# A change to a kernel

A Trainium2 kernel in raw Bass. Each change is traced through the code before it is run; then its result is given, and at the end why.

## The inputs

The reference program's inputs, by name, type and shape:

~~~text
x: float32 [16, 256, 512]
ctx_2048: float32 [16, 256, 512]
L0_attn_W_Q: float32 [16, 512, 128]
L0_attn_W_K: float32 [16, 512, 128]
L0_attn_W_V: float32 [16, 512, 128]
L0_attn_W_O: float32 [16, 128, 512]
L0_attn_b_Q: float32 [16, 128]
L0_attn_b_K: float32 [16, 128]
L0_attn_b_V: float32 [16, 128]
L0_attn_b_O: float32 [512]
L0_xattn_Wh: float32 [4, 128, 128]
L0_xattn_wg_w: float32 [512, 512]
L0_xattn_wo_w: float32 [512, 512]
L0_xattn_gn_gamma: float32 [512]
L0_xattn_gn_beta: float32 [512]
L0_ffn_w1: float32 [1408, 512]
L0_ffn_w2: float32 [1408, 512]
L0_ffn_w3: float32 [512, 1408]
~~~

## The kernel

This version passes the check below. Parts that the changes do not touch are left out, as marked.

~~~python
from contextlib import ExitStack
import concourse.bass as bass
from concourse import mybir
F32 = mybir.dt.float32
F32R = mybir.dt.float32r
ACT = mybir.ActivationFunctionType
ALU = mybir.AluOpType
AX_X = mybir.AxisListType.X
P = 128
BATCH, SEQ, DIM = 16, 256, 512
HEADS, DH = 16, 128
CH = DIM // P
TPB = SEQ // P
# ... lines 14 to 18 left out
KEYS = P + SEQ
# ... lines 20 to 22 left out
XH = DIM // DH
# ... lines 24 to 26 left out
ABS_COLS = DIM * FF // P // (GROUPS * BATCH)
# ... lines 28 to 31 left out
def after(events):
    return events + 1
class Batch:
    def __init__(self, c, it=0, hg=0):
# ... lines 36 to 38 left out
        self.index = 2 * it + c
        at = c if isinstance(it, int) else None
        self.first, self.second, self.last = (at == 0), (at == 1), (at == BATCH - 1)
        self.all = BATCH * hg + self.index
        self.start = isinstance(self.all, int) and self.all < 2
        self.end = self.last and isinstance(hg, int) and hg == GROUPS - 1
    def next(self):
        return Batch(0, 0, self.hg + 1) if self.last else Batch(self.c + 1, self.it, self.hg)
    def prev(self):
        return Batch(BATCH - 1, 0, self.hg - 1) if self.first else Batch(self.c - 1, self.it, self.hg)
def over_batches(eng, body):
    body(Batch(0))
    with eng.Fori(0, (BATCH - 2) // 2) as it:
        body(Batch(1, it))
        body(Batch(2, it))
    body(Batch(BATCH - 1))
# ... lines 55 to 77 left out
def decoder_kernel(nc, t, out):
    with ExitStack() as ctx:
        def sb(name, shape, dt=F32, scope=ctx):
            return scope.enter_context(nc.sbuf_tensor(name, shape, dt))
        def sem(name):
            return ctx.enter_context(nc.semaphore(name))
# ... lines 84 to 86 left out
        acc = sb("acc", [P, TILES, DIM])
        ident = sb("ident", [P, P])
        mask = sb("mask", [P, SEQ])
        bias_all = sb("bias_all", [P, GROUPS * 3 * GH])
        bo_rows = sb("bo_rows", [P, DIM])
# ... lines 92 to 99 left out
        phase_a = ExitStack()
# ... lines 101 to 103 left out
        x_raw = sb("x_raw", [P, 2, CH * SEQ], F32, phase_a)
        x_hi = sb("x_hi", [P, 2, CH, SEQ], F32R, phase_a)
        x_lo = sb("x_lo", [P, 2, CH, SEQ], F32R, phase_a)
        q_hi = sb("q_hi", [P, SEQ], F32R, phase_a)
        q_lo = sb("q_lo", [P, SEQ], F32R, phase_a)
        k_hi = sb("k_hi", [P, SEQ], F32R, phase_a)
        k_lo = sb("k_lo", [P, SEQ], F32R, phase_a)
        v_hi = sb("v_hi", [P, 2, TPB, GH * DH], F32R, phase_a)
        v_lo = sb("v_lo", [P, 2, TPB, GH * DH], F32R, phase_a)
        z_hi = sb("z_hi", [P, 2, GH, SEQ], F32R, phase_a)
        z_lo = sb("z_lo", [P, 2, GH, SEQ], F32R, phase_a)
        probs = sb("probs", [P, KEYS], F32, phase_a)
        pt_hi = sb("pt_hi", [P, KEYS], F32R, phase_a)
        pt_lo = sb("pt_lo", [P, KEYS], F32R, phase_a)
        negmax = sb("negmax", [P, TPB], F32, phase_a)
        rowsum = sb("rowsum", [P, TPB], F32, phase_a)
        inv = sb("inv", [P, TPB], F32, phase_a)
        w_abs = sb("w_abs", [P, 2, 3 * ABS_COLS], F32, phase_a)
        phase_a.close()
        cross = ExitStack()
        ctx_raw = sb("ctx_raw", [P, 2, CH * SEQ], F32, cross)
        ctx_hi = sb("ctx_hi", [P, 2, CH, SEQ], F32R, cross)
        ctx_lo = sb("ctx_lo", [P, 2, CH, SEQ], F32R, cross)
        xn = sb("xn", [P, 2, TPB, DIM], F32, cross)
        xt_hi = sb("xt_hi", [P, 2, CH, SEQ], F32R, cross)
        xt_lo = sb("xt_lo", [P, 2, CH, SEQ], F32R, cross)
        a_hi = sb("a_hi", [P, XH, KEYS], F32R, cross)
        a_lo = sb("a_lo", [P, XH, KEYS], F32R, cross)
        ones_r = sb("ones_r", [P, P], F32R, cross)
        wh_hi = sb("wh_hi", [P, XH, DH], F32R, cross)
        wh_lo = sb("wh_lo", [P, XH, DH], F32R, cross)
        cross_1 = ExitStack()
        wtot = sb("wtot", [P, 3], F32, cross_1)
        zeros = sb("zeros", [P, P], F32, cross_1)
        power_all = sb("power_all", [P, TILES, 1], F32, cross_1)
        wx_raw = sb("wx_raw", [P, 2, XH * DH], F32, cross_1)
        decay = sb("decay", [P, XH, KEYS], F32, cross_1)
        a_raw = sb("a_raw", [P, XH, KEYS], F32, cross_1)
        g_hi = sb("g_hi", [P, XH, DH], F32R, cross_1)
        g_lo = sb("g_lo", [P, XH, DH], F32R, cross_1)
        xq_hi = sb("xq_hi", [P, 2, XH, SEQ], F32R, cross_1)
# ... lines 145 to 161 stand in the diff
        f_raw = sb("f_raw", [P, RING, 512], F32, ffn)
        f_neg = sb("f_neg", [P, 2, 512], F32, ffn)
        f_w = sb("f_w", [P, 3 * FC, 512], F32R, ffn)
        xn2 = sb("xn2", [P, 2, TPB, DIM], F32, ffn)
        xt2_hi = sb("xt2_hi", [P, 2, CH, SEQ], F32R, ffn)
        xt2_lo = sb("xt2_lo", [P, 2, CH, SEQ], F32R, ffn)
        sig = sb("sig", [P, 2, 512], F32, ffn)
        hid = sb("hid", [P, 2, 512], F32, ffn)
        hid_hi = sb("hid_hi", [P, 2, 512], F32R, ffn)
        hid_lo = sb("hid_lo", [P, 2, 512], F32R, ffn)
        y3 = sb("y3", [P, 4, DIM], F32, ffn)
        ffn.close()
        def bias_of(b, kind, h):
            column = (b.hg * 3 + kind) * GH + h
            return bias_all[:, column:column + 1] if isinstance(column, int) else bias_all[:, bass.ds(column, 1)]
        UNIT_V, UNIT_QK, UNIT_O = 0, 4, 12
        def unit_qk(kind, h):
            return UNIT_QK + 2 * h + kind
        s_const = sem("s_const")
        s_primed = sem("s_primed")
        s_wdma = [sem(f"s_wdma{i}") for i in range(RING)]
        s_xdma = [sem(f"s_xdma{i}") for i in range(2)]
        s_accin = [sem(f"s_accin{i}") for i in range(2)]
        progress = (s_bias, s_whi, s_wlo, s_x, s_q, s_k, s_v, s_o, s_scores, s_pt, s_z,
         s_qhi, s_khi, s_vhi, s_exp, s_pthi, s_zhi,
         s_max, s_qlo, s_klo, s_vlo, s_inv, s_norm, s_ptlo, s_zlo, s_acc, s_xhi) = tuple(
            sem(n) for n in
            "s_bias s_whi s_wlo s_x s_q s_k s_v s_o s_scores s_pt s_z "
            "s_qhi s_khi s_vhi s_exp s_pthi s_zhi "
# ... lines 191 to 197 stand in the diff
                 "s_g s_ghi s_glo s_whsplit s_wh s_araw s_ahi s_alo s_back s_xv s_xvhi s_xvlo s_xo s_gate s_relu "
                 "s_yc s_ys s_wy s_wyt s_wythi s_wytlo s_xout s_res s_gohi s_golo s_abs s_ones "
                 "s_tot s_totps s_thr s_neg s_fw s_up s_sig s_hid s_hhi s_hlo s_down s_y3 s_y3n s_yout").split()
        (s_bo, s_bn, s_aggr, s_var, s_rdev, s_mean, s_xn, s_xt, s_xthi, s_xtlo, s_ctxhi, s_ctxlo, s_xq, s_xqhi, s_xqlo, s_xs,
         s_g, s_ghi, s_glo, s_whsplit, s_wh, s_araw, s_ahi, s_alo, s_back, s_xv, s_xvhi, s_xvlo, s_xo, s_gate,
         s_relu, s_yc, s_ys, s_wy, s_wyt, s_wythi, s_wytlo, s_xout, s_res, s_gohi, s_golo, s_abs, s_ones,
         s_tot, s_totps, s_thr, s_neg, s_fw, s_up, s_sig, s_hid, s_hhi, s_hlo, s_down, s_y3, s_y3n,
         s_yout) = later = tuple(sem(n) for n in names)
        block = ctx.enter_context(nc.Block())
        @block.sync
        def _(sp):
            def load_w(hg, u):
                if not (isinstance(hg, int) and hg * UNITS + u < RING):
                    sp.wait_ge(s_wlo, after(hg * UNITS + u - RING + 1))
                sp.dma_start(w_raw[:, u % RING, :], pick(t["w_attn"].rearrange("u p n -> p u n"), hg * UNITS + u)
                             ).then_inc(s_wdma[u % RING], 16)
            def load_abs(b):
                if not b.start:
                    sp.wait_ge(s_abs, after(b.all - 1))
                sp.dma_start(w_abs[:, b.slot, :], pick(t["w_abs"].rearrange("b p n -> p b n"), b.all)
                             ).then_inc(s_absdma[b.slot], 16)
            def load_residual(b):
                if not b.start:
                    sp.wait_ge(s_accin[b.slot], 16 * b.half)
                sp.dma_start(pick(acc, TPB * b.index, TPB), pick(t["x"], TPB * b.index, TPB)
                             ).then_inc(s_accin[b.slot], 16)
            def load_x(b, residual):
                if not b.start:
                    sp.wait_ge(s_x, after(b.all - 1))
                sp.dma_start(x_raw[:, b.slot, :], pick(t["xT"].rearrange("b p n -> p b n"), b.index)
# ... lines 228 to 230 left out
            def inner_x(hg, residual):
                with sp.Fori(0, (BATCH - 2) // 2) as it:
# ... lines 233 to 240 left out
                load_x(Batch(1, 0, hg + 1), False)
                for u in range(RING, UNITS):
                    load_w(hg + 1, u)
                load_abs(Batch(1, 0, hg + 1))
            load_x(Batch(0), False)
            for u in range(2):
                load_w(0, u)
            for dst, src in ((bias_all, "biases"), (ident, "identity"), (mask, "causal"), (bo_rows, "b_o")):
                sp.dma_start(dst[:, :], t[src]).then_inc(s_const, 16)
                if src == "biases":
                    load_w(0, 2)
                    load_w(0, 3)
            load_residual(Batch(0))
            sp.wait_ge(s_primed, 2)
            for u in range(RING, UNITS):
                load_w(0, u)
                if u == 9:
                    load_x(Batch(1), True)
            load_abs(Batch(0))
            load_abs(Batch(1))
            inner_x(0, True)
            ahead(0)
            with sp.Fori(1, GROUPS - 1) as hg:
                inner_x(hg, False)
                ahead(hg)
            inner_x(GROUPS - 1, False)
            sp.wait_ge(s_acc, after(GROUPS * TILES))
            for dst, src in ((wx_raw, "w_head"), (decay, "decay")):
                sp.dma_start(dst[:, :, :], t[src]).then_inc(s_const2, 16)
            def load_ctx(n, b):
                if not isinstance(n, int) or n >= 2:
# ... lines 272 to 287 stand in the diff
            sp.wait_ge(s_res, after(TILES))
            for u in range(3 * FC):
                if u >= RING:
                    sp.wait_ge(s_fw, after(u - RING + 1))
                sp.dma_start(f_raw[:, u % RING, :], t["w_ffn"][u, :, :]).then_inc(s_fdma[u % RING], 16)
            def store(p):
                for k in range(4):
                    sp.wait_ge(s_y3n, after(4 * p + k + 1))
                    sp.dma_start(pick(out, 4 * p + k), y3[:, k, :]).then_inc(s_yout, 16)
            with sp.Fori(0, PAIRS) as p:
                store(p)
            sp.wait_ge(s_yout, after(16 * TILES))
        @block.gpsimd
        def _(pool):
            for group in progress, later:
                for s in group:
                    pool.sem_inc(s, 1)
                pool.sem_inc(s_primed, 1)
            def split_x(b):
                pool.wait_ge(s_xdma[b.slot], (PAIRS * b.hg + b.half + 1) * 16)
                if not b.start:
                    pool.wait_ge(s_k, after(GH * (b.all - 1)))
                hi = x_hi[:, b.slot, :, :].rearrange("p c n -> p (c n)")
                pool.nop(nofuse=True)
                nc.gpsimd.tensor_copy(hi, x_raw[:, b.slot, :]).then_inc(s_xhi, 1)
                pool.wait_ge(s_xhi, after(b.all + 1))
                nc.gpsimd.tensor_tensor(out=x_lo[:, b.slot, :, :].rearrange("p c n -> p (c n)"),
                                        in0=x_raw[:, b.slot, :], in1=hi.bitcast(F32),
                                        op=ALU.subtract).then_inc(s_x, 1)
            def add_bo(b):
                pool.wait_ge(s_accin[b.slot], 16 * (b.half + 1))
                for tt in range(TPB):
                    a = pick(acc, TPB * b.index + tt)
                    nc.gpsimd.tensor_tensor(out=a, in0=a, in1=bo_rows[:, :], op=ALU.add).then_inc(s_bo, 1)
            def group_0(b):
                if b.first:
                    pool.wait_ge(s_const, 64)
                    pool.wait_ge(s_x, after(1))
                add_bo(b)
                if not b.last:
                    split_x(b.next())
            over_batches(pool, group_0)
            with pool.Fori(1, GROUPS) as hg:
                split_x(Batch(0, 0, hg))
                with pool.Fori(0, (BATCH - 2) // 2) as it:
                    split_x(Batch(1, it, hg))
                    split_x(Batch(2, it, hg))
                split_x(Batch(BATCH - 1, 0, hg))
            pool.wait_ge(s_acc, after(GROUPS * TILES))
            for constant, value in ((power_all[:, :, :], -0.5), (power[:, :, :], -0.5),
                                    (ones_r[:, :].bitcast(F32), 1.0), (zeros[:, :], 0.0)):
                nc.gpsimd.memset(constant, value).then_inc(s_ones, 1)
            def inverse_root(n, k, count, out_ap):
                pool.wait_ge(s_var, after(n + 1))
                nc.gpsimd.tensor_tensor(out=out_ap, in0=variance[:, k:k + count, :], in1=power[:, 0:count, :],
                                        op=ALU.pow).then_inc(s_rdev, 1)
            def stat_column(which, tile, count, column):
                st = stats[which][:, tile:tile + count, :] if isinstance(tile, int) else \
                    stats[which][:, bass.ds(tile, count), :]
                return st[:, :, column:column + 1]
            def ctx_split(n, b):
                pool.wait_ge(s_ctxhi, after(n + 1))
                nc.gpsimd.tensor_tensor(out=ctx_lo[:, b.slot, :, :].rearrange("p c n -> p (c n)"),
# ... lines 351 to 363 stand in the diff
                    inverse_root(n + k, 2 + k % 2, 1, rdev[:, k % 2:k % 2 + 1, :])
                    if more and k < 2:
                        ctx_split(2 * p + BATCH + 2 + k, Batch(2 + k, p))
                for k in range(4):
                    inverse_root(n + 4 + k, k % 2, 1, stat_column(1, 4 * p + k, 1, 1))
            with pool.Fori(0, PAIRS - 1) as p:
                pass_2(p, True)
            pass_2(PAIRS - 1, False)
            with pool.Fori(0, PAIRS) as p:
                for k in range(0, 4, 2):
                    inverse_root(1 + 2 * TILES + 2 * p + k // 2, k, 2, rdev[:, k:k + 2, :])
        @block.tensor
        def _(pe):
            def mm3(out_ap, left, right, first, last):
                (lh, ll), (rh, rl) = left, right
                pe.matmul(out_ap, lh, rh, start=first, stop=False, skip_group_check=True)
                pe.matmul(out_ap, lh, rl, start=False, stop=False, skip_group_check=True)
                return pe.matmul(out_ap, ll, rh, start=False, stop=last, skip_group_check=True)
            def project(ps, kind, h, b, done):
                u = unit_qk(kind, h)
                for c in range(CH):
                    w = [x[:, u, c * DH:(c + 1) * DH] for x in (w_hi, w_lo)]
                    x = [x[:, b.slot, c, :] for x in (x_hi, x_lo)]
                    mm = mm3(ps[:, 0:SEQ], w, x, c == 0, c == CH - 1)
                mm.then_inc(done, 1)
            def queries_keys(b, h, part):
                if b.first:
                    pe.wait_ge(s_wlo, after(b.hg * UNITS + unit_qk(part, h) + 1))
                if h == 0 and part == 0:
                    pe.wait_ge(s_x, after(b.all + 1))
                project(ps_k if part else ps_q, part, h, b, s_k if part else s_q)
            def values(b, tt, part):
# ... lines 396 to 399 left out
                for c in HALVES[part]:
                    if b.first:
# ... lines 402 to 404 left out
                    mm = mm3(ps_v[:, :], x, w, c == 0, c == CH - 1)
# ... lines 406 to 421 left out
            def mix(b, h):
# ... lines 423 to 427 left out
                for kt in range(TPB):
                    v = [x[:, b.slot, kt, h * DH:(h + 1) * DH] for x in (v_hi, v_lo)]
                    p = [x[:, 0:SEQ] if kt == 0 else x[:, SEQ:KEYS] for x in (pt_hi, pt_lo)]
                    mm = mm3(ps_z[:, kt * P:SEQ], v, p, kt == 0, kt == TPB - 1)
                mm.then_inc(s_z, 1)
            def outputs(b, tt, part):
# ... lines 434 to 437 left out
                for h in HALVES[part]:
                    if b.first:
# ... lines 440 to 451 left out
            def attend(b):
                for h in range(GH):
# ... lines 454 to 458 left out
                    for part in range(2):
                        if h < TPB and not (b.start and b.first):
# ... lines 461 to 470 left out
            def transpose_rows(rows, slot, base):
                for c in range(CH):
                    for tt in range(TPB):
                        mm = pe.transpose(bank[base + c // 2][:, c % 2 * SEQ + tt * P:c % 2 * SEQ + (tt + 1) * P],
# ... lines 475 to 477 left out
            pe.wait_ge(s_const2, 32)
            for h in range(XH):
# ... lines 480 to 486 left out
            def cross_rows(b):
                pe.wait_ge(s_xn, after(b.index + 1))
                pe.wait_ge(s_xtlo, after(b.index))
                transpose_rows(xn, b.slot, 0)
            def cross_queries(b):
                pe.wait_ge(s_xtlo, after(b.index + 1))
                pe.wait_ge(s_xqlo, after(b.index))
                for h in range(XH):
                    g = [x[:, h, :] for x in (g_hi, g_lo)]
                    x = [x[:, b.slot, h, :] for x in (xt_hi, xt_lo)]
                    mm = mm3(bank[2 + h // 2][:, h % 2 * SEQ:(h % 2 + 1) * SEQ], g, x, True, True)
                mm.then_inc(s_xq, 1)
            def cross_scores(b):
                pe.wait_ge(s_xqlo, after(b.index + 1))
                pe.wait_ge(s_ctxlo, after(b.index + 1))
                for h in range(XH):
                    for kt in range(TPB):
                        c = [x[:, b.slot, h, kt * P:(kt + 1) * P] for x in (ctx_hi, ctx_lo)]
                        q = [x[:, b.slot, h, kt * P:SEQ] for x in (xq_hi, xq_lo)]
                        mm = mm3(bank[4 + h][:, kt * SEQ:kt * SEQ + SEQ - kt * P], c, q, False, b.last)
                mm.then_inc(s_xs, 1)
            cross_rows(Batch(0))
            for h in range(XH):
# ... lines 510 to 512 left out
            def pass_1(b):
                if not b.last:
                    cross_rows(b.next())
                cross_queries(b)
                if not b.first:
                    cross_scores(b.prev())
            over_batches_1(pe, pass_1)
            def cross_values(p, j, tt):
                pe.wait_ge(s_ctxlo, after(2 * p + BATCH + j + 1))
                for h in range(XH):
# ... lines 523 to 529 left out
            def cross_mix(p, st):
                for h in range(XH):
# ... lines 532 to 535 left out
                    if st == 1:
                        a = [x[:, h, SEQ:KEYS] for x in (a_hi, a_lo)]
# ... lines 538 to 543 left out
            def gate_rows(p, k, parts=range(2)):
# ... lines 545 to 549 left out
                for c in [c for part in parts for c in HALVES[part]]:
                    x = [x[:, k // 2, c, k % 2 * P:(k % 2 + 1) * P] for x in (xt_hi, xt_lo)]
                    mm = mm3(bank[0], x, [x[:, 0, c, :] for x in (wgo_hi, wgo_lo)], c == 0, c == CH - 1)
                if parts[-1] == 1:
                    mm.then_inc(s_gate, 1)
            def turn_wy(p, k):
                pe.wait_ge(s_wy, after(4 * p + k + 1))
                for c in range(CH):
                    mm = pe.transpose(bank[2 + k % 2][:, c * P:(c + 1) * P], gate[:, k, c * P:(c + 1) * P],
                                      ident[:, :])
                mm.then_inc(s_wyt, 1)
            def cross_output(p, k):
# ... lines 562 to 564 left out
                elif k:
                    pe.wait_ge(s_res, after(4 * p + k - 1))
                for c in range(CH):
                    mm = mm3(bank[1 - k % 2], [x[:, k % 2, c, :] for x in (wyt_hi, wyt_lo)],
                             [x[:, 1, c, :] for x in (wgo_hi, wgo_lo)], c == 0, c == CH - 1)
# ... lines 570 to 584 left out
            pe.wait_ge(s_golo, after(1))
            def pass_2(p, more):
# ... lines 587 to 610 left out
                pe.wait_ge(s_golo, after(2))
# ... lines 612 to 627 left out
            def up(p, f, first):
                if first:
# ... lines 630 to 634 left out
                for m in range(2):
                    for c in range(CH):
                        w = f_w[:, 3 * f + m, c * P:(c + 1) * P]
                        for i, x in enumerate((xt2_hi, xt2_lo)):
                            mm = pe.matmul(bank[f % 2 * 2 + m].rearrange("p (j n) -> p j n", j=2), w, x[:, :, c, :],
                                           start=(c == 0 and i == 0), stop=(c == CH - 1 and i == 1),
                                           skip_group_check=True)
                mm.then_inc(s_up, 1)
            def down(p, f, first):
                if first:
# ... lines 645 to 657 left out
            def pass_3(p, first, more):
                for f in range(FC):
                    up(p, f, first)
# ... lines 661 to 663 left out
                    if f >= 1:
                        down(p, f - 1, first)
# ... lines 666 to 668 left out
                down(p, FC - 1, first)
# ... lines 670 to 675 left out
        def _(act):
            def split_w(hg, u):
                act.wait_ge(s_wdma[u % RING], (hg * (UNITS // RING) + u // RING + 1) * 16)
                if not isinstance(hg, int) or hg:
                    if u >= UNIT_O:
                        act.wait_ge(s_o, after(hg * TILES))
                    elif UNIT_V <= u < UNIT_V + CH:
# ... lines 683 to 685 left out
                nc.scalar.copy(w_hi[:, u, :], w_raw[:, u % RING, :]).then_inc(s_whi, 1)
            def qk_hi(b, h, part):
# ... lines 688 to 690 left out
                nc.scalar.activation((k_hi if part else q_hi)[:, :], (ps_k if part else ps_q)[:, 0:SEQ],
                                     ACT.Identity, bias=bias_of(b, part, h)
                                     ).then_inc(s_khi if part else s_qhi, 1)
            def v_split(b, tt):
                act.wait_ge(s_v, after(TPB * b.all + tt + 1))
                nc.scalar.copy(v_hi[:, b.slot, tt, :], ps_v[:, :]).then_inc(s_vhi, 1)
# ... lines 697 to 703 left out
            def pt_split(b, h):
                n = GH * b.all + h
                act.wait_ge(s_pt, after(n + 1))
                nc.scalar.copy(pt_hi[:, :], ps_pt[:, 0:KEYS]).then_inc(s_pthi, 1)
            def z_split(b, h):
# ... lines 709 to 711 left out
                nc.scalar.activation(z_hi[:, b.slot, h, :], ps_z[:, 0:SEQ], ACT.Identity,
# ... lines 713 to 721 left out
            nc.scalar.copy(x_hi[:, 0, :, :].rearrange("p c n -> p (c n)"), x_raw[:, 0, :]).then_inc(s_xhi, 1)
# ... lines 723 to 732 left out
            def attend(b):
                for h in range(GH):
# ... lines 735 to 740 left out
                    for u in SPLIT_FIRST[h] if b.first else ():
                        split_w(b.hg, u)
                    for u in SPLIT_LAST[h] if b.last and not b.end else ():
# ... lines 744 to 746 left out
                    z_split(b, h)
                    if h == 1:
                        sum_abs(b)
            over_groups(act, attend)
            act.wait_ge(s_acc, after(GROUPS * TILES))
            act.wait_ge(s_const2, 32)
            def ctx_split(n, b):
                act.wait_ge(s_ctxdma[b.slot], (n // 2 + 1) * 16 if isinstance(n, int) else
                            (b.half + 1) * 16 if n is b.index else (b.half + 1 + PAIRS) * 16)
                nc.scalar.copy(ctx_hi[:, b.slot, :, :].rearrange("p c n -> p (c n)"), ctx_raw[:, b.slot, :]
                               ).then_inc(s_ctxhi, 1)
            def split_banks(hi, base, done):
                nc.scalar.copy(hi, psum[:, base:base + 2, :]).then_inc(done, 1)
            def xt_split(n, slot, base):
                act.wait_ge(s_xt, after(n + 1))
                split_banks(xt_hi[:, slot, :, :].rearrange("p (a c) n -> p a (c n)", a=2), base, s_xthi)
            def xq_split(b):
                act.wait_ge(s_xq, after(b.index + 1))
                if not b.start:
                    act.wait_ge(s_xs, after(b.index - 1))
                split_banks(xq_hi[:, b.slot, :, :].rearrange("p (a h) n -> p a (h n)", a=2), 2, s_xqhi)
            act.wait_ge(s_g, after(1))
            nc.scalar.copy(g_hi[:, :, :].rearrange("p h e -> p (h e)"), bank[2]).then_inc(s_ghi, 1)
            nc.scalar.copy(wh_hi[:, :, :].rearrange("p h e -> p (h e)"), wx_raw[:, 0, :]).then_inc(s_whsplit, 1)
            xt_split(0, 0, 0)
            def pass_1(b):
                if not b.start:
                    act.wait_ge(s_xs, after(b.index - 1))
                ctx_split(b.index, b)
                if not b.last:
                    if not b.first:
# ... lines 778 to 783 stand in the diff
            act.wait_ge(s_xq, after(BATCH - 1))
            xt_split(BATCH, 0, 0)
            act.wait_ge(s_xs, after(BATCH))
            ctx_split(BATCH + 1, Batch(1))
            act.wait_ge(s_araw, after(3))
            nc.scalar.copy(a_hi[:, :, :], a_raw[:, :, :]).then_inc(s_ahi, 1)
            def xv_split(p, j, tt):
                act.wait_ge(s_xv, after(4 * p + 2 * j + tt + 1))
                act.wait_ge(s_xo, after(2 * p))
                nc.scalar.copy(xv_hi[:, tt, :, j, :], bank[2 + tt].rearrange("p (h e) -> p h e", h=XH)
                               ).then_inc(s_xvhi, 1)
            def keep_rows(n, rows, j, p):
                act.wait_ge(s_xn, after(n + 1))
                nc.scalar.copy(pick(acc, 4 * p + 2 * j, TPB), rows[:, j, :, :]).then_inc(s_back, 1)
# ... lines 798 to 804 stand in the diff
                act.wait_ge(s_xout, after(4 * p + k - 1) if k else after(4 * p))
                nc.scalar.copy(wyt_hi[:, k % 2, :, :].rearrange("p c n -> p (c n)"), bank[2 + k % 2]
                               ).then_inc(s_wythi, 1)
            for tt in range(TPB):
                xv_split(0, 0, tt)
# ... lines 810 to 821 stand in the diff
                        act.wait_ge(s_xv, after(4 * p + 2 * j + 2))
                        ctx_split(2 * p + BATCH + 2 + j, Batch(2 + j, p))
                relu(p, 0)
                if more:
                    xv_split(p + 1, 0, 0)
                    xv_split(p + 1, 0, 1)
                relu(p, 1)
                if more:
                    xt_split(2 * p + BATCH + 2, 0, 2)
                    keep_rows(2 * p + BATCH + 2, xn, 0, p + 1)
                relu(p, 2)
                if more:
                    xv_split(p + 1, 1, 0)
                    xv_split(p + 1, 1, 1)
                wyt_split(p, 0)
                relu(p, 3)
                for k in range(1, 4):
                    wyt_split(p, k)
                if more:
                    xt_split(2 * p + BATCH + 3, 1, 2)
                    keep_rows(2 * p + BATCH + 3, xn, 1, p + 1)
            with act.Fori(0, PAIRS - 1) as p:
                pass_2(p, True)
            pass_2(PAIRS - 1, False)
            def xt2_split(p, j):
                act.wait_ge(s_xt, after(2 * p + 2 * BATCH + j + 1))
                split_banks(xt2_hi[:, j, :, :].rearrange("p (a c) n -> p a (c n)", a=2), 2 - 2 * j, s_xthi)
            def hidden(p, f):
                n = FC * p + f
                act.wait_ge(s_up, after(n + 1))
                act.wait_ge(s_hid, after(n - min(f, 1)))
# ... lines 853 to 855 left out
                nc.scalar.copy(hid_hi[:, f % 2, :], hid[:, f % 2, :]).then_inc(s_hhi, 1)
# ... lines 857 to 871 left out
        def _(dve):
            def split_w(hg, u):
                dve.wait_ge(s_whi, after(hg * UNITS + u + 1))
                nc.vector.tensor_tensor(out=w_lo[:, u, :], in0=w_raw[:, u % RING, :],
                                        in1=w_hi[:, u, :].bitcast(F32), op=ALU.subtract).then_inc(s_wlo, 1)
            def low(out_ap, ps, bias_ap, hi_ap, done):
                nc.vector.scalar_tensor_tensor(out=out_ap, in0=ps, scalar=bias_ap, in1=hi_ap.bitcast(F32),
                                               op0=ALU.add, op1=ALU.subtract).then_inc(done, 1)
            def qk_lo(b, h, part):
                n = GH * b.all + h
                dve.wait_ge(s_khi if part else s_qhi, after(n + 1))
                low((k_lo if part else q_lo)[:, :], (ps_k if part else ps_q)[:, 0:SEQ], bias_of(b, part, h),
                    (k_hi if part else q_hi)[:, :], s_klo if part else s_qlo)
            def v_split(b, tt):
                dve.wait_ge(s_vhi, after(TPB * b.all + tt + 1))
                nc.vector.tensor_tensor(out=v_lo[:, b.slot, tt, :], in0=ps_v[:, :],
                                        in1=v_hi[:, b.slot, tt, :].bitcast(F32),
                                        op=ALU.subtract).then_inc(s_vlo, 1)
            def row_max(b, h):
# ... lines 891 to 893 left out
                for qt in range(TPB):
                    s = ps_s[:, qt * P:qt * P + (qt + 1) * P]
                    nc.vector.tensor_tensor_reduce(s, s, mask[:, SEQ - (qt + 1) * P:SEQ], -SCALE, 3e38,
# ... lines 897 to 905 left out
            def pt_split(b, h):
                n = GH * b.all + h
                dve.wait_ge(s_pthi, after(n + 1))
                nc.vector.tensor_tensor(out=pt_lo[:, :], in0=ps_pt[:, 0:KEYS], in1=pt_hi[:, :].bitcast(F32),
                                        op=ALU.subtract).then_inc(s_ptlo, 1)
            def z_split(b, h):
                n = GH * b.all + h
                dve.wait_ge(s_zhi, after(n + 1))
                low(z_lo[:, b.slot, h, :], ps_z[:, 0:SEQ], bias_of(b, 2, h), z_hi[:, b.slot, h, :], s_zlo)
            def add_output(b, tt):
                n = TPB * b.index + tt
# ... lines 917 to 929 left out
            def row_stats_1(b, tt):
                dve.wait_ge(s_acc, after(TPB * b.all + tt + 1))
                dve.nop(nofuse=True)
                nc.vector.bn_stats(bn_raw[:, tt, :], pick(acc, TPB * b.index + tt)).then_inc(s_bn, 1)
            def keep_stats_1(b):
                n = TPB * b.index
# ... lines 936 to 944 left out
            nc.vector.tensor_tensor(out=x_lo[:, 0, :, :].rearrange("p c n -> p (c n)"), in0=x_raw[:, 0, :],
                                    in1=x_hi[:, 0, :, :].rearrange("p c n -> p (c n)").bitcast(F32),
                                    op=ALU.subtract).then_inc(s_x, 1)
# ... lines 948 to 957 left out
            def attend(b):
                for h in range(GH):
                    row_max(b, h)
                    if isinstance(b.hg, int) and b.hg == GROUPS - 1 and not b.first:
                        if 1 <= h <= TPB:
                            row_stats_1(b.prev(), h - 1)
                        elif h == GH - 1:
                            keep_stats_1(b.prev())
                    if b.first and not (h == 0 and b.start):
                        for u in SPLIT_FIRST[h - 1] if h else SPLIT_LAST[GH - 1]:
                            split_w(b.hg, u)
                    if b.last and h and not b.end:
# ... lines 970 to 979 left out
                    if h < TPB:
                        if not (b.start and b.first):
                            add_output(b.prev(), h)
                    elif not b.end:
# ... lines 984 to 994 left out
            def minus(out_ap, a, hi, done):
                nc.vector.tensor_tensor(out=out_ap, in0=a, in1=hi.bitcast(F32), op=ALU.subtract).then_inc(done, 1)
# ... lines 997 to 1006 left out
            def normal_rows(which, tile, rows, slot):
                for tt in range(TPB):
                    st = pick(stats[which], tile + tt)
                    last = nc.vector.tensor_scalar(rows[:, slot, tt, :], pick(acc, tile + tt), st[:, 0:1], st[:, 1:2],
                                                   ALU.subtract, ALU.mult)
                last.then_inc(s_xn, 1)
            def norm_1(b):
                if not b.start:
                    dve.wait_ge(s_xt, after(b.index - 1))
                normal_rows(0, TPB * b.index, xn, b.slot)
            def xt_low(n, slot, base, hi, lo):
                dve.wait_ge(s_xthi, after(n + 1))
                minus(lo[:, slot, :, :].rearrange("p (a c) n -> p a (c n)", a=2), psum[:, base:base + 2, :],
                      hi[:, slot, :, :].rearrange("p (a c) n -> p a (c n)", a=2), s_xtlo)
            def xq_low(b):
                dve.wait_ge(s_xqhi, after(b.index + 1))
                minus(xq_lo[:, b.slot, :, :].rearrange("p (a h) n -> p a (h n)", a=2), psum[:, 2:4, :],
                      xq_hi[:, b.slot, :, :].rearrange("p (a h) n -> p a (h n)", a=2), s_xqlo)
# ... lines 1025 to 1030 left out
            for i, sign in enumerate((0.5, -0.5)):
                nc.vector.tensor_scalar(thr[:, i, :], bank[3][:, 0:3], 1.0 / (DIM * FF), 1e-8, ALU.mult, ALU.add
# ... lines 1033 to 1038 left out
            minus(g_lo[:, :, :].rearrange("p h e -> p (h e)"), bank[2],
# ... lines 1040 to 1042 left out
            minus(wh_lo[:, :, :].rearrange("p h e -> p (h e)"), wx_raw[:, 0, :],
                  wh_hi[:, :, :].rearrange("p h e -> p (h e)"), s_wh)
            def pass_1(b):
                if not b.last:
                    xt_low(b.next().index, b.next().slot, 0, xt_hi, xt_lo)
                xq_low(b)
                if isinstance(b.index, int) and b.index >= BATCH - 2:
                    dve.wait_ge(s_xt, after(b.index + 1))
                    normal_rows(0, TPB * b.slot, xn, b.slot)
                else:
                    norm_1(b.next().next())
            over_batches_1(dve, pass_1)
            dve.wait_ge(s_xs, after(BATCH))
            nc.vector.tensor_tensor(out=a_raw[:, :, :], in0=psum[:, 4:8, 0:KEYS], in1=decay[:, :, :],
                                    op=ALU.mult).then_inc(s_araw, 1)
            dve.wait_ge(s_araw, after(1))
            flat = a_raw[:, :, :].rearrange("p h n -> p (h n)")
            nc.vector.scalar_tensor_tensor(out=flat, in0=flat, scalar=-1.0, in1=flat, op0=ALU.mult, op1=ALU.max
                                           ).then_inc(s_araw, 1)
            dve.wait_ge(s_araw, after(2))
            nc.vector.tensor_scalar(flat, flat, 1.0, None, ALU.max).then_inc(s_araw, 1)
            def norm_2(p, j):
                n = 2 * p + j
                dve.wait_ge(s_xt, after(n + BATCH - 1))
                dve.wait_ge(s_back, after(n - 1))
                normal_rows(0, TPB * n, xn, j)
            def xv_low(p, j, tt):
                dve.wait_ge(s_xvhi, after(4 * p + 2 * j + tt + 1))
                minus(xv_lo[:, tt, :, j, :], bank[2 + tt].rearrange("p (h e) -> p h e", h=XH),
                      xv_hi[:, tt, :, j, :], s_xvlo)
            xt_low(BATCH, 0, 0, xt_hi, xt_lo)
            for tt in range(TPB):
                xv_low(0, 0, tt)
            for tt in range(TPB):
# ... lines 1077 to 1087 stand in the diff
                return psum[:, 4 + 2 * (k % 2):6 + 2 * (k % 2), :].rearrange(
                    "p a (h j e) -> p (a h) j e", h=2, j=2)[:, :, k // 2, :]
            def group_stats(p, k):
                dve.wait_ge(s_xo, after(2 * p + k % 2 + 1))
                row_variance(8 * p + N1 + k, 8 * p + S1 + k, 2, 2 + k % 2, [group(p, k)], GN_EPS)
            def group_norm(p, k):
                y = y_raw[:, k % 2, :]
                nc.vector.scalar_tensor_tensor(out=y.rearrange("p (h e) -> p h e", h=XH), in0=group(p, k),
                                               scalar=bn[:, 2 + k % 2, 0:1],
                                               in1=gamma[:, :].rearrange("p (h e) -> p h e", h=XH),
                                               op0=ALU.subtract, op1=ALU.mult).then_inc(s_yc, 1)
                dve.wait_ge(s_yc, after(4 * p + k + 1))
                dve.wait_ge(s_rdev, after(8 * p + S1 + k + 1))
                nc.vector.scalar_tensor_tensor(out=y, in0=y, scalar=rdev[:, k % 2, 0:1], in1=beta[:, :],
                                               op0=ALU.mult, op1=ALU.add).then_inc(s_ys, 1)
            def gated(p, k):
                dve.wait_ge(s_relu, after(4 * p + k + 1))
                dve.wait_ge(s_ys, after(4 * p + k + 1))
                nc.vector.tensor_tensor(out=gate[:, k, :], in0=gate[:, k, :], in1=y_raw[:, k % 2, :],
                                        op=ALU.mult).then_inc(s_wy, 1)
            def wyt_low(p, k):
                dve.wait_ge(s_wythi, after(4 * p + k + 1))
                minus(wyt_lo[:, k % 2, :, :].rearrange("p c n -> p (c n)"), bank[2 + k % 2],
                      wyt_hi[:, k % 2, :, :].rearrange("p c n -> p (c n)"), s_wytlo)
            def residual(p, k):
                tile = 4 * p + k
                dve.wait_ge(s_back, after(2 * p + k // 2 + 1))
                dve.wait_ge(s_xout, after(tile + 1))
                a = pick(acc, tile)
                nc.vector.tensor_tensor(out=a, in0=bank[1 - k % 2], in1=a, op=ALU.add).then_inc(s_res, 1)
# ... lines 1118 to 1168 left out
            def ternary(u):
# ... lines 1170 to 1174 left out
                nc.vector.scalar_tensor_tensor(out=f_w[:, u, :], in0=f_raw[:, u % RING, :],
                                               scalar=thr[:, 0, m:m + 1], in1=f_neg[:, u % 2, :],
                                               op0=ALU.is_gt, op1=ALU.subtract).then_inc(s_fw, 1)
# ... lines 1178 to 1183 left out
            def hidden_low(p, f):
                dve.wait_ge(s_hhi, after(FC * p + f + 1))
                minus(hid_lo[:, f % 2, :], hid[:, f % 2, :], hid_hi[:, f % 2, :], s_hlo)
# ... lines 1187 to 1196 left out
            def last_rows(p, k):
                dve.wait_ge(s_rdev, after(2 * p + S2 + k // 2 + 1))
                for i in range(k, k + 2):
                    nc.vector.tensor_scalar(y3[:, i, :], y3[:, i, :], bn[:, i, 0:1], rdev[:, i, 0:1],
                                            ALU.subtract, ALU.mult).then_inc(s_y3n, 1)
            xt_low(2 * BATCH, 0, 2, xt2_hi, xt2_lo)
            xt_low(2 * BATCH + 1, 1, 0, xt2_hi, xt2_lo)
            def pass_3(p, first, more):
                if first:
                    for u in range(3):
                        ternary(u)
                for f in range(FC):
                    if first and f + 1 < FC:
# ... lines 1210 to 1213 left out
                    if not first and f < 4:
# ... lines 1215 to 1228 left out
def kernel(**inputs):
# ... lines 1230 to 1235 left out
    for g in range(GROUPS):
        hs = range(g * GH, (g + 1) * GH)
        q = [i["L0_attn_W_Q"][h].reshape(CH, P, DH).transpose(1, 0, 2).reshape(P, 512) for h in hs]
        k = [i["L0_attn_W_K"][h].reshape(CH, P, DH).transpose(1, 0, 2).reshape(P, 512) for h in hs]
        v = _np.concatenate([i["L0_attn_W_V"][h].reshape(CH, P, 1, DH) for h in hs], axis=2).reshape(CH, P, GH * DH)
# ... lines 1241 to 1243 left out
    gam = 1.0 - 2.0 ** (-5.0 - _np.arange(XH))
    expo = _np.arange(SEQ)[None, :] - _np.arange(SEQ)[:, None]
    full = _np.where(expo <= 0, gam[:, None, None] ** _np.minimum(expo, 0), 0.0)
    full = (full / _np.sqrt(full.sum(-1))[:, None, :] / _np.sqrt(float(DH))).transpose(2, 0, 1)
    by_chunks = lambda w: w.reshape(CH, P, -1).transpose(1, 0, 2)
    w1, w2, w3 = (i[f"L0_ffn_w{n}"] for n in (1, 2, 3))
    w_ffn = _np.stack([w1.reshape(FC, P, CH, P).transpose(0, 3, 2, 1).reshape(FC, P, 512),
                       w2.reshape(FC, P, CH, P).transpose(0, 3, 2, 1).reshape(FC, P, 512),
                       w3.T.reshape(FC, P, DIM)], axis=1)
    wh = i["L0_xattn_Wh"]
    in_rows = lambda v: _np.broadcast_to(v, (P, DIM))
    arrays = {
        "xT": i["x"].reshape(BATCH, SEQ, CH, P).transpose(0, 3, 2, 1).reshape(BATCH, P, CH * SEQ),
        "x": i["x"].reshape(TILES, P, DIM).transpose(1, 0, 2),
# ... lines 1258 to 1260 left out
        "ctxT": i["ctx_2048"].reshape(BATCH, SEQ, CH, P).transpose(0, 3, 2, 1).reshape(BATCH, P, CH * SEQ),
# ... lines 1262 to 1264 left out
        "gamma": in_rows(i["L0_xattn_gn_gamma"]),
        "beta": in_rows(i["L0_xattn_gn_beta"]),
        "w_gate": by_chunks(i["L0_xattn_wg_w"]),
        "w_out": by_chunks(i["L0_xattn_wo_w"]),
# ... lines 1269 to 1281 left out
    out = nc.dram_tensor("out_0", (BATCH, SEQ, DIM), F32, kind="ExternalOutput").ap()
# ... lines 1283 to 1285 left out
~~~

## The check

Each version is built for the chip and then run in the instruction-level simulator with its race detector on. The run must end, and the outputs must be finite and agree with the reference within bounds. A version can fail by a data race, a semaphore race, a deadlock, NaN or inf, wrong values, a read of memory that it has not written, or a refusal by the build. The simulator fills memory that was never written with NaN and refuses most reads of bytes that still belong to an earlier tile.

## Change 1, to the kernel above

~~~diff
--- before.py
+++ after.py
@@ -145,17 +145,19 @@
         xq_lo = sb("xq_lo", [P, 2, XH, SEQ], F32R, cross_1)
         cross_1.close()
         cross_2 = ExitStack()
-        wgo_hi = sb("wgo_hi", [P, 2, CH, DIM], F32R, cross_2)
-        wgo_lo = sb("wgo_lo", [P, 2, CH, DIM], F32R, cross_2)
-        gamma = sb("gamma", [P, DIM], F32, cross_2)
-        beta = sb("beta", [P, DIM], F32, cross_2)
         xv_hi = sb("xv_hi", [P, TPB, XH, 2, DH], F32R, cross_2)
         xv_lo = sb("xv_lo", [P, TPB, XH, 2, DH], F32R, cross_2)
         gate = sb("gate", [P, 4, DIM], F32, cross_2)
-        wgo_raw = gate
         y_raw = sb("y_raw", [P, 2, DIM], F32, cross_2)
         wyt_hi = sb("wyt_hi", [P, 2, CH, P], F32R, cross_2)
         wyt_lo = sb("wyt_lo", [P, 2, CH, P], F32R, cross_2)
+        gamma = sb("gamma", [P, DIM], F32, cross_2)
+        beta = sb("beta", [P, DIM], F32, cross_2)
+        wgo_hi = sb("wgo_hi", [P, 2, CH, DIM], F32R, cross_2)
+        unsplit = ExitStack()
+        wgo_raw = sb("wgo_raw", [P, 2, CH, DIM], F32, unsplit)
+        unsplit.close()
+        wgo_lo = sb("wgo_lo", [P, 2, CH, DIM], F32R, cross_2)
         cross_2.close()
         cross.close()
         ffn = ExitStack()
@@ -191,7 +193,8 @@
             "s_max s_qlo s_klo s_vlo s_inv s_norm s_ptlo s_zlo s_acc s_xhi".split())
         s_out = sem("s_out")
         s_ctxdma = [sem(f"s_ctxdma{i}") for i in range(2)]
-        s_const2, s_gdma, s_odma = (sem(n) for n in "s_const2 s_gdma s_odma".split())
+        s_const2, s_gdma = (sem(n) for n in "s_const2 s_gdma".split())
+        s_wgo = [sem(f"s_wgo{i}") for i in range(2)]
         s_absdma = [sem(f"s_absdma{i}") for i in range(2)]
         s_fdma = [sem(f"s_fdma{i}") for i in range(RING)]
         names = ("s_bo s_bn s_aggr s_var s_rdev s_mean s_xn s_xt s_xthi s_xtlo s_ctxhi s_ctxlo s_xq s_xqhi s_xqlo s_xs "
@@ -272,16 +275,19 @@
                     sp.wait_ge(s_ctxlo, after(n - 1))
                 sp.dma_start(ctx_raw[:, b.slot, :], pick(t["ctxT"].rearrange("b p n -> p b n"), b.index)
                              ).then_inc(s_ctxdma[b.slot], 16)
-            over_batches(sp, lambda b: load_ctx(b.index, b))
+            def pass_1(b):
+                load_ctx(b.index, b)
+                if b.first:
+                    sp.dma_start(wgo_raw[:, 0, :, :], t["w_gate"]).then_inc(s_wgo[0], 16)
+                elif b.last:
+                    sp.dma_start(wgo_raw[:, 1, :, :], t["w_out"]).then_inc(s_wgo[1], 16)
+            over_batches(sp, pass_1)
             load_ctx(BATCH, Batch(0))
             load_ctx(BATCH + 1, Batch(1))
             sp.wait_ge(s_xs, after(BATCH))
             sp.wait_ge(s_alo, after(1))
             for dst, src in ((gamma, "gamma"), (beta, "beta")):
                 sp.dma_start(dst[:, :], t[src]).then_inc(s_gdma, 16)
-            sp.dma_start(wgo_raw[:, :, :], t["w_gate"]).then_inc(s_gdma, 16)
-            sp.wait_ge(s_golo, after(1))
-            sp.dma_start(wgo_raw[:, :, :], t["w_out"]).then_inc(s_odma, 16)
             with sp.Fori(0, PAIRS - 1) as p:
                 load_ctx(2 * p + BATCH + 2, Batch(2, p))
                 load_ctx(2 * p + BATCH + 3, Batch(3, p))
@@ -351,13 +357,22 @@
                                         in0=ctx_raw[:, b.slot, :],
                                         in1=ctx_hi[:, b.slot, :, :].rearrange("p c n -> p (c n)").bitcast(F32),
                                         op=ALU.subtract).then_inc(s_ctxlo, 1)
+            def wgo_split(i):
+                pool.wait_ge(s_gohi, after(i + 1))
+                nc.gpsimd.tensor_tensor(out=wgo_lo[:, i, :, :], in0=wgo_raw[:, i, :, :],
+                                        in1=wgo_hi[:, i, :, :].bitcast(F32), op=ALU.subtract).then_inc(s_golo, 1)
             pool.wait_ge(s_ones, after(2))
             pool.wait_ge(s_var, after(1))
             nc.gpsimd.tensor_tensor(out=stats[0][:, :, 1:2], in0=stats[0][:, :, 1:2], in1=power_all[:, :, :],
                                     op=ALU.pow).then_inc(s_rdev, 1)
-            over_batches(pool, lambda b: ctx_split(b.index, b))
+            def pass_1(b):
+                ctx_split(b.index, b)
+                if b.first:
+                    wgo_split(0)
+            over_batches(pool, pass_1)
             ctx_split(BATCH, Batch(0))
             ctx_split(BATCH + 1, Batch(1))
+            wgo_split(1)
             def pass_2(p, more):
                 n = 1 + 8 * p
                 for k in range(4):
@@ -778,6 +793,11 @@
                         act.wait_ge(s_xq, after(b.index))
                     xt_split(b.next().index, b.next().slot, 0)
                 xq_split(b)
+                if b.first:
+                    wgo_split(0)
+            def wgo_split(i):
+                act.wait_ge(s_wgo[i], 16)
+                nc.scalar.copy(wgo_hi[:, i, :, :], wgo_raw[:, i, :, :]).then_inc(s_gohi, 1)
             over_batches_1(act, pass_1)
             act.wait_ge(s_xs, after(BATCH - 1))
             ctx_split(BATCH, Batch(0))
@@ -798,7 +818,6 @@
             def relu(p, k):
                 act.wait_ge(s_gate, after(4 * p + k + 1))
                 act.wait_ge(s_wyt, after(4 * p))
-                act.wait_ge(s_golo, after(2))
                 nc.scalar.activation(gate[:, k, :], bank[0], ACT.Relu).then_inc(s_relu, 1)
             def wyt_split(p, k):
                 act.wait_ge(s_wyt, after(4 * p + k + 1))
@@ -810,12 +829,9 @@
             keep_rows(BATCH, xn, 0, 0)
             for tt in range(TPB):
                 xv_split(0, 1, tt)
-            act.wait_ge(s_gdma, 48)
-            nc.scalar.copy(wgo_hi[:, 0, :, :], wgo_raw[:, :, :]).then_inc(s_gohi, 1)
             xt_split(BATCH + 1, 1, 0)
             keep_rows(BATCH + 1, xn, 1, 0)
-            act.wait_ge(s_odma, 16)
-            nc.scalar.copy(wgo_hi[:, 1, :, :], wgo_raw[:, :, :]).then_inc(s_gohi, 1)
+            wgo_split(1)
             def pass_2(p, more):
                 if more:
                     for j in range(2):
@@ -1077,11 +1093,8 @@
                 xv_low(0, 1, tt)
             dve.wait_ge(s_ahi, after(1))
             minus(a_lo[:, :, :], a_raw[:, :, :], a_hi[:, :, :], s_alo)
-            dve.wait_ge(s_gohi, after(1))
-            minus(wgo_lo[:, 0, :, :], wgo_raw[:, :, :], wgo_hi[:, 0, :, :], s_golo)
             xt_low(BATCH + 1, 1, 0, xt_hi, xt_lo)
-            dve.wait_ge(s_gohi, after(2))
-            minus(wgo_lo[:, 1, :, :], wgo_raw[:, :, :], wgo_hi[:, 1, :, :], s_golo)
+            dve.wait_ge(s_gdma, 32)
             N1 = TILES
             S1 = 1
             def group(p, k):
~~~

### Trace

1. The diff in order.
   - Allocation: the `cross_2` order changes. `xv_hi`, `xv_lo`, `gate`, `y_raw` and `wyt_*` come first, then `gamma`, `beta`, `wgo_hi`. `wgo_raw` becomes its own tensor, closed at once, with `wgo_lo` placed over it.
   - Semaphores: `s_odma` goes; the pair `s_wgo` comes.
   - Sync: `w_gate` loads after context 0 and `w_out` after context 15, in place of the two late loads.
   - Pool: `wgo_split` computes `wgo_lo`, for i=0 in batch 0 and for i=1 after context split 17.
   - Scalar: `wgo_split(0)` in batch 0 and `wgo_split(1)` before pass 2; the `s_golo` wait leaves `relu`.
   - Vector: both `wgo_lo` subtractions and their `s_gohi` waits go; `dve.wait_ge(s_gdma, 32)` comes.

2. Byte map of `cross_1`, per partition from its base, with XH = 512/128 = 4, KEYS = 384 and 32 tiles. Small padding is ignored.
   - `wtot` 0–12, `zeros` 12–524, `power_all` 524–652
   - `wx_raw` 652–4748, `decay` 4748–10892, `a_raw` 10892–17036
   - `g_hi` to 19084, `g_lo` to 21132, `xq_hi` to 29324, `xq_lo` to 37516

   `cross_1.close()` comes directly before `cross_2 = ExitStack()`, so `cross_2` starts at the same base.

3. Byte map of the new `cross_2`.
   - `xv_hi` 0–8192, `xv_lo` 8192–16384, `gate` 16384–24576
   - `y_raw` to 28672, `wyt_hi` to 32768, `wyt_lo` to 36864
   - `gamma` to 38912, `beta` to 40960
   - `wgo_hi` 40960–57344, `wgo_raw` and `wgo_lo` both 57344–73728

   In the old order `wgo_hi`, `wgo_lo`, `gamma` and `beta` filled 0–36864 and `xv_hi` began there. The total is 73728 in both orders, so space does not grow.

4. Does the early `w_gate` load hit live `cross_1` data? It writes 57344–65536, above 37516, and `wgo_hi` begins at 40960. No `cross_1` tensor reaches either. Earlier phase-A users are behind `sp.wait_ge(s_acc, after(GROUPS * TILES))`. This closes by address.

5. Does `wgo_lo` over `wgo_raw` destroy its own input? In the pool subtraction, `out=wgo_lo[:, i]` and `in0=wgo_raw[:, i]` name the same bytes with the same element size and order, so each element is read before its own place is written. The scalar copy into `wgo_hi` precedes it through `pool.wait_ge(s_gohi, after(i + 1))`. The load of slot 1 writes 65536–73728, clear of slot 0. Operands are SBUF, which GpSimd may use. Closed.

6. Can the new waits hang? Pool in batch 0 waits for `s_gohi` after 1, which needs scalar `xq_split(0)` and then `s_wgo[0]` at 16. `xq_split(0)` needs `s_xq` from `cross_queries(0)`, whose printed waits are `s_xtlo` and `s_xqlo`, not context 1. Sync issues `w_gate` straight after context 0. Slot 1 needs `w_out`, issued after context 15. `relu` loses its wait because `gate` no longer serves as `wgo_raw`. Nothing printed closes a cycle.

7. `gamma` at 36864–38912 overlaps the tail of `xq_lo`. Its load follows `sp.wait_ge(s_xs, after(BATCH))`, when the last score matmul has read `xq_lo`. Vector now waits `s_gdma` at 32, both loads in full, before `group_norm`. Closed.

8. `xv_hi` at 0–8192 lies over `wx_raw` and part of `decay`. `decay` is read by the vector multiply that produces the first `s_araw`; scalar takes `act.wait_ge(s_araw, after(3))` before the `a_hi` copy and `xv_split(0, 0, tt)`. That use is over.

9. `xv_lo` at 8192–16384 lies over `a_raw` at 10892–17036, sharing 10892–16384. Is `a_raw` dead when `xv_lo` is first written? The scalar reader is the `a_hi` copy, issued before any `xv_split`. The second reader is on vector: `minus(a_lo[:, :, :], a_raw[:, :, :], a_hi[:, :, :], s_alo)`.

   The vector order is `xt_low(BATCH, ...)`, `xv_low(0, 0, tt)` for tt 0 and 1, `xv_low(0, 1, tt)` for tt 0 and 1, then `dve.wait_ge(s_ahi, after(1))`, then that `minus`. All four writes of `xv_lo` are issued before the read of `a_raw`. For tt=0 the row spans 8192–12288, of which 10892–12288 is `a_raw`. For tt=1 it is 12288–16384, wholly inside `a_raw`. With j=0 and j=1 every 512-byte block is covered. Padding of a few dozen bytes does not alter this.

   In the old layout `xv_lo` started at 45056, past `cross_1`, so this order was harmless; the overlay then on `a_raw` was `wgo_hi`, whose load chain waited for `s_alo`.

10. Is the overlap ordered? The last `xv_low(0, 1, 1)` increments `s_xvlo`. The following `minus` waits only for `s_ahi` after 1, which scalar raised before the first `xv_split`; it says nothing of that `xv_lo` write. So two back-to-back vector instructions write and read 12288–16384 with no semaphore between. The Trainium skill (VectorE: DVE Perf Modes) states that the drain does not make a same-engine read after write safe and that a semaphore is needed. The kernel treats it so elsewhere: `dve.wait_ge(s_araw, after(1))` stands between two vector steps on `a_raw`. Here nothing takes that role.

11. Even were the writes ordered, `a_raw` would hold low parts of the values, and `a_lo` would become that residue minus `a_hi`, which spoils the product in `cross_mix`. Values would be wrong but finite. No semaphore is reused wrongly: after Pool's priming increment, `s_golo` and `s_gohi` still count two events, each from one engine.

12. Weighing: the new placement of `wgo_*` closes by address, and the new waits can be met. The placement of `xv_lo` does not close: its writes land on `a_raw` before the `a_lo` subtraction on every schedule, and the last of them is unordered with that read. With the race detector on, the unordered pair should be reported first, ahead of the wrong values that would otherwise follow. The forecast is a data race.

Verdict before the run: it fails with a data race (chance of passing: 4 in 100).

### Result

The version read memory that it had not written, or went out of bounds.

~~~text
RuntimeError: Attempt to read data for sbuf tensor a_raw (id: 57) accessed memory that's potentially conflicting with
  - xv_lo (line 81, 
~~~

## Trying a fix

Steps 9 and 10 found this: `a_raw` (id 57) in the message is the input of the `a_lo` subtraction, `xv_lo` the tensor already written there. The message is cut after "line 81," so its byte range is unseen. The subtraction must precede every `xv_low`.

~~~diff
--- before.py
+++ after.py
@@ -1088,10 +1088,11 @@
                       xv_hi[:, tt, :, j, :], s_xvlo)
             xt_low(BATCH, 0, 0, xt_hi, xt_lo)
+            dve.wait_ge(s_ahi, after(1))
+            minus(a_lo[:, :, :], a_raw[:, :, :], a_hi[:, :, :], s_alo)
+            dve.wait_ge(s_alo, after(1))
             for tt in range(TPB):
                 xv_low(0, 0, tt)
             for tt in range(TPB):
                 xv_low(0, 1, tt)
-            dve.wait_ge(s_ahi, after(1))
-            minus(a_lo[:, :, :], a_raw[:, :, :], a_hi[:, :, :], s_alo)
             xt_low(BATCH + 1, 1, 0, xt_hi, xt_lo)
             dve.wait_ge(s_gdma, 32)
~~~

Both readers of `a_raw` now finish before `xv_lo` is written: `s_ahi` covers the scalar copy, `s_alo` the vector subtraction. The `a_hi` copy precedes every `xv_split`, so the earlier wait needs no later vector work and should not hang. No count or space total changes. The remaining risk lies in left-out lines: `ffn` tensors now fall on different `cross_2` tensors, and a hidden conflict there could show next. A pass is likely. Chance of passing: 80 in 100.

The patched version passed the check.

The run confirms that subtracting before the first `xv_low` passes the check; the patched version was not run on a chip. It cures the fault and keeps the change and the overlap. The added `s_alo` wait was not tested alone. "The subtraction must precede every `xv_low`" holds only while `xv_lo` covers `a_raw`: giving `xv_lo` other bytes would be another place to mend.

## Why change 1 failed

The message decides: the simulator refused a read through `a_raw` of bytes that `xv_lo`, written before that read, had taken. Before the change, `wgo_hi` and `wgo_lo` lay over `a_raw`; each split waited for a load that sync issued after `s_alo`.

A chip would be harmed too: VectorE's queue is FIFO by the Trainium skill's PSUM page, so most of `a_lo` would be taken from overwritten data. Not run.

The trace in hindsight. Step 9 found the bytes and the order. Step 12 went wrong in the class: "the race detector on, the unordered pair should be reported first". That assumed, unchecked, that the race report precedes the ownership check.

Step 12 itself says that the writes land before the subtraction on every schedule. That is too broad for the last write, which step 10 leaves unordered with the read, but the earlier writes made the fault certain, and it was the one to forecast. Whether the race detector would also object to the failing version was not run.

Step 11 is too broad: 16384–17036 of `a_raw` keeps its values. Step 10 is too broad in its range: the last call, `xv_low(0, 1, 1)`, writes only the j=1 blocks of 12288–16384. Step 9 also omits that the old `wgo_lo`, from 16384, covered the tail of `a_raw`.

In the patched version `xv_lo` still covers `a_raw`, but the write before read of step 10 is gone: the subtraction reads first, and the `s_alo` wait stands before the writes.

To carry over. When reordering tensors in a scope that reuses another scope's bytes, recompute which old tensor lies under each moved one and compare its last use with the first new write. If the write is sure to precede a read of the old tensor, as it is here by one in-order queue, forecast the checker's ownership refusal before a race.
